# Binary-convolution block with layer norms and top-two mixture-of-experts feed-forward

A Trainium2 kernel in raw Bass, and a series of changes to it. Each change is traced through the code, then its result is given.

The kernel takes 16 images as eight pairs, two images of 64 channels on 128 partitions, and runs each engine as its own program ordered only by semaphores. The tensor engine centres each pair, convolves the signs with sign weights, and forms group variances; the scalar engine copies PSUM results out and squares the values held in `us`, and the vector engine adds the residual (`residual`), computes inverse deviations and scales tokens (`tokens`) by a `spread` of those deviations. A short routing phase then picks two experts per image, after which a loop over pairs runs `up`, `gelu`, `down` and `mixture`, followed by a second normalisation through `spread_out` and `normalise`. All eight PSUM banks of `ps` are reused many times, so each new matmul into a bank must be ordered, by its own wait or through a chain of waits, after the last read of its previous contents.

## The inputs

The reference program's inputs, by name, type and shape:

~~~text
x: float32 [16, 64, 32, 32]
L0_conv_weight: float32 [64, 3, 3, 64]
L0_ffn_Wr: float32 [64, 8]
L0_ffn_br: float32 [8]
L0_ffn_W1: float32 [8, 64, 128]
L0_ffn_b1: float32 [8, 128]
L0_ffn_W2: float32 [8, 128, 64]
L0_ffn_b2: float32 [8, 64]
L0_ffn_gamma: float32 [64]
L0_ffn_beta: float32 [64]
~~~

## The kernel

This version passes the check below. Parts that the changes do not touch are left out, as marked.

~~~python
from contextlib import ExitStack
import numpy as np
import concourse.bass as bass
from concourse import mybir
N_IMG, CH, H, W = 16, 64, 32, 32
TOK = H * W
PAIRS = N_IMG // 2
EXPERTS, FFN = 8, 128
HALF = TOK // 2
ROWS_HALF = H // 2
PW = W + 2
PADDED = (H + 2) * PW
REGIONS = 2 * PADDED
QUARTER = TOK // 4
EPS_LN = 1e-5
CAPACITY = float(-(-N_IMG * TOK * 5 // (4 * EXPERTS)))
RSTD_SCALE = 128.0
W1_SCALE = 64.0
C_CENTER, C_SUM, C_IOTA8, C_PART, C_EYE, C_ONES = 0, 128, 160, 168, 169, 185
C_LOAD = C_ONES + 128
C32 = C_LOAD + 16
C_NEGMEAN, C_SPREAD, C_ID16 = 0, 128, 640
C16 = C_ID16 + 64
GROUP = [(0, 1), (2, 3), (4, 5), (6, 7)]
GROUPS = len(GROUP)
SQ_SLOTS = 3
GROUP += [(PAIRS + p,) for p in range(PAIRS)]
GROUP_OF = {n: g for g, members in enumerate(GROUP) for n in members}
VAR_AT = {2: 0, 4: 1}
SPREAD_AT = {3: (0, 1), 5: (2, 3)}
EARLY = 4
FILL_START, FILL_CONV, FILL_SPREAD, FILL_UP, FILL_LAST = 7, 4, 17, (3, 6, 8), (6, 18)
MAGIC = float(0x5F3759DF)
ZERO_OF = [0, 1, 1, 1, 2, 2, 2, 2]
def constants():
    c = np.zeros((128, C32), np.float32)
    for b in (0, 64):
        c[b:b + 64, C_CENTER + b:C_CENTER + b + 64] = np.eye(64) - 1.0 / CH
        c[b:b + 64, C_SUM + b // 64] = 1.0 / CH
    c[:, C_IOTA8:C_IOTA8 + 8] = np.arange(8) - 8
    c[:, C_PART] = np.arange(128)
    c[0:16, C_EYE:C_EYE + 16] = np.eye(16)
    c[:, C_ONES:C_ONES + 128] = 1.0
    c[:, C_LOAD:C_LOAD + 16] = TOK / CAPACITY
    d = np.zeros((128, C16), np.float16)
    for b in (0, 64):
        d[b:b + 64, C_NEGMEAN + b:C_NEGMEAN + b + 64] = -1.0 / CH
    for j in range(4):
        for b in (0, 1):
            for part in (0, 2):
                d[32 * j + part + b, C_SPREAD + 128 * j + 64 * b:C_SPREAD + 128 * j + 64 * b + 64] = 1 / RSTD_SCALE
    d[0:64, C_ID16:C_ID16 + 64] = np.eye(64)
    return c, d
def metaformer(nc, x, conv_w, Wr, br, W1, b1, W2, b2, gamma, beta, const32, const16, out):
    F32, F16, I32, F8 = mybir.dt.float32, mybir.dt.float16, mybir.dt.int32, mybir.dt.float8e4
    ALU, ACT, AX = mybir.AluOpType, mybir.ActivationFunctionType, mybir.AxisListType
    LO, HI = slice(0, 64), slice(64, 128)
    IMG = (LO, HI)
    x_pairs = x.rearrange("(q b) c h w -> q (b c) (h w)", b=2)
    out_pairs = out.rearrange("(q b) c h w -> q (b c) (h w)", b=2)
    with ExitStack() as ctx:
        def sb(name, shape, dt=F32):
            return ctx.enter_context(nc.sbuf_tensor(name, shape, dt))
        def sem(name):
            return ctx.enter_context(nc.semaphore(name))
        xs = sb("xs", [128, PAIRS, TOK])
        us = sb("us", [128, PAIRS, TOK])
        conv16 = sb("conv16", [128, PAIRS, TOK], F16)
        split = sb("split", [128, PAIRS, 2, TOK], F16)
        signs = sb("signs", [128, PAIRS, REGIONS], F8)
# ... lines 71 to 112 left out
        top_exp = sb("top_exp", [N_IMG, 2])
        diag = sb("diag", [N_IMG, 2, 2, N_IMG])
        picks = sb("picks", [128, 2, N_IMG])
        offs = sb("offs", [1, 2, 32], I32)
        hot = sb("hot", [EXPERTS, 32])
        wden = sb("wden", [EXPERTS, 2, N_IMG])
        b1sel = sb("b1sel", [128, 32])
        b2sel = sb("b2sel", [128, PAIRS])
        ps = ctx.enter_context(nc.psum_tensor("ps", [128, 8, 512], F32))
        cen_ps = [(ps[:, b, :], ps[:, c, :]) for b, c in ((0, 1), (5, 6), (0, 1), (4, 7)) + ((0, 1),) * (PAIRS - 4)]
        conv_ps = [ps[:, b:b + 2, :] for b in (2,) * (PAIRS - 1) + (0,)]
        var_ps = ps[:, 4, :]
        spread_ps = [ps[:, b:b + 2, :] for b in (5, 5, 5, 0, 5, 2, 5, 2)]
        misc_ps = ps[:, 7, :]
        picks_ps = (ps[:, 5, 0:32], ps[:, 6, 0:32])
        b1_ps = ps[:, 4, 0:32]
        b2_ps = ps[:, 7, 112:112 + PAIRS]
        hid_ps = (ps[:, 0:2, :], ps[:, 2:4, :])
        y_ps = ps[:, 5:7, :]
        def out_spread_ps(p, h):
            return ps[:, 7, :] if p < PAIRS - 2 else ps[:, 2 * (PAIRS - 1 - p) + h, :]
        s_x0 = [sem(f"x_half_loaded{h}") for h in range(2)]
        s_x = [sem(f"x_loaded{p}") for p in range(PAIRS)]
        s_c32 = sem("const32_loaded")
        s_c16c = sem("const16_loaded")
        s_cw = sem("conv_weights_loaded")
        s_w1 = sem("w1_loaded")
        s_w2 = sem("w2_loaded")
        s_w = sem("weights_loaded")
        s_zero = sem("zeroed")
        s_zero_v = sem("rstd_columns_zeroed")
        s_cw_sign = sem("conv_weight_signs")
        s_cw_prep = sem("conv_weight_steps")
# ... lines 146 to 153 left out
        s_sign = sem("signs_done")
        s_keep = sem("centred_kept")
        s_edge = sem("edge_products")
        s_prod0 = sem("first_products_done")
        s_prod = sem("products_done")
        s_stack = [sem(f"stacked{b}") for b in range(3)]
        s_conv = sem("conv_done")
        s_c16 = sem("conv16_done")
        s_cc = sem("conv_centred")
        s_xc = sem("residual_centred")
        s_sq = sem("squares_done")
# ... lines 165 to 196 left out
        def padded(ap):
            return ap.rearrange("q (r c) -> q r c", c=PW)
# ... lines 199 to 221 left out
            def stack_signs(p, b):
                shifted = signs[IMG[b], p, 1:PADDED].rearrange("q (o n) -> q o n", o=1)\
                    .broadcast_to([64, 2, PADDED - 1])
                dst = stack[IMG[1 - b], p % 3, b, :].rearrange("q (o n) -> q o n", o=2)[:, :, 0:PADDED - 1]
                sp.dma_start(dst, shifted).then_inc(s_stack[p % 3], 16)
            def stack_own(p, b, regions):
                at = slice(PADDED * regions[0], PADDED * (regions[-1] + 1))
                sp.dma_start(stack[IMG[b], p % 3, b, at], signs[IMG[b], p, at]).then_inc(s_stack[p % 3], 16)
# ... lines 230 to 245 left out
            def split_pair(p):
                sp.wait_ge(s_ul, p + 1)
                for b in range(2):
                    sp.dma_start(split[IMG[b], p, b, :], uh[IMG[b], p % 2, :]).then_inc(s_split[p], 16)
                    sp.dma_start(split[IMG[1 - b], p, b, :], ul[IMG[b], p % 2, :]).then_inc(s_split[p], 16)
# ... lines 251 to 274 left out
        def _(pe):
            def centre(p, h):
                if p == 0:
                    pe.wait_ge(s_x0[h], 16)
                elif h == 0:
                    pe.wait_ge(s_x[p], 16)
                if p == 0 and h == 0:
                    pe.wait_ge(s_c32, 16)
                if p == 3 and h == 1:
                    pe.wait_ge(s_cw_done, 1)
                elif h == 0 and p in (2, 4):
                    pe.wait_ge(s_keep, p - 1)
                elif h == 0 and p > 4:
                    pe.wait_ge(s_keep, p)
                nc.tensor.matmul(cen_ps[p][h], c32[:, C_CENTER:C_CENTER + 128],
                                 xs[:, p, h * HALF:(h + 1) * HALF], start=True, stop=True).then_inc(s_cen, 1)
            def turn_conv_weights():
                pe.wait_ge(s_cw_ord, 6)
                pe.wait_ge(s_c16c, 16)
                tr = misc_ps[:, 0:384].bitcast(F16).rearrange("q (n o) -> q n o", o=64)
                n = 0
                for b in range(2):
                    for r in range(3):
                        for h in range(2):
                            mm = nc.tensor.transpose(tr[:, n, :], cwo[:, b, r, h, :, :].rearrange("o t i -> o (t i)"),
                                                     c16[0:64, C_ID16:C_ID16 + 64])
                            n += 1
                mm.then_inc(s_cw_tr, 1)
            def convolve(p, halves=(0, 1)):
                if 0 in halves:
                    pe.wait_ge(s_stack[p % 3], 64 * (p // 3 + 1) + (32 if p % 3 == 0 else 0))
                if p == 0:
                    pe.wait_ge(s_cw_done, 1)
                for h in halves:
                    if 1 <= p < PAIRS - 1:
                        pe.wait_ge(s_xc, 2 * (p - 1) + h + 1)
                    elif p == PAIRS - 1:
                        pe.wait_ge(s_u, 4)
                    for r in range(3):
                        for t in range(2):
                            for b in range(2):
                                rows = padded(stack[:, p % 3, b, t * PADDED:(t + 1) * PADDED])
                                at = ROWS_HALF * h + r
                                mm = nc.tensor.matmul(conv_ps[p][IMG[b], h, :], cwT[:, b, r, t, :],
                                                      rows[:, at:at + ROWS_HALF, t:t + W],
                                                      start=(r == 0 and t == 0), stop=(r == 2 and t == 1),
                                                      skip_group_check=True)
                    mm.then_inc(s_conv, 1)
            def centre_conv(p, h):
                pe.wait_ge(s_c16, 2 * p + h + 1)
                nc.tensor.matmul(conv_ps[p][:, h, :], c16[:, C_NEGMEAN:C_NEGMEAN + 128],
                                 conv16[:, p, h * HALF:(h + 1) * HALF], start=False, stop=True,
                                 skip_group_check=True).then_inc(s_cc, 1)
            def variances(g):
                pairs = len(GROUP[g])
                pe.wait_ge(s_sq, GROUP[g][-1] + 1 + (g == len(GROUP) - 1))
                if g == 0:
                    pe.wait_ge(s_keep, 4)
                else:
                    pe.wait_ge(s_vt, g)
                run = pairs * QUARTER
                for j in range(4):
                    at = j * run % TOK
                    runs = sq[:, GROUP[g][j * run // TOK] % SQ_SLOTS, at:at + run]
                    mm = nc.tensor.matmul(var_ps[32 * j:32 * j + 32, 0:run], c32[:, C_SUM:C_SUM + 32],
                                          runs, start=True, stop=True)
                mm.then_inc(s_var, 1)
            def spread(p):
                g = GROUP_OF[p]
                if p == GROUP[g][0]:
                    pe.wait_ge(s_rt, g + 1)
                if p == 0:
                    pe.wait_ge(s_keep, 2)
                elif p == 3:
                    pe.wait_ge(s_keep, PAIRS)
                elif p == 5:
                    pe.wait_ge(s_xc, 2 * (PAIRS - 1))
                else:
                    pe.wait_ge(s_u, (p + 1) // 2 * 2 - 1)
                for h in range(2):
                    if len(GROUP[g]) == 1:
                        for j in range(2):
                            q = 2 * h + j
                            mm = nc.tensor.matmul(spread_ps[p][:, h, j * QUARTER:(j + 1) * QUARTER],
                                                  c16[:, C_SPREAD + 128 * q:C_SPREAD + 128 * (q + 1)],
                                                  rstd_t[:, g % 2, 0:QUARTER], start=True, stop=True)
                    else:
                        q = 2 * (p - GROUP[g][0]) + h
                        mm = nc.tensor.matmul(spread_ps[p][:, h, :],
                                              c16[:, C_SPREAD + 128 * q:C_SPREAD + 128 * (q + 1)],
                                              rstd_t[:, g % 2, :], start=True, stop=True)
                mm.then_inc(s_sp, 1)
            def fill(n, bank=4):
                for i in range(n):
                    nc.tensor.matmul(ps[:, bank, :], zeros[:, 0:128], zeros[:], start=True, stop=True)
            pe.wait_ge(s_zero_v, 1)
            fill(FILL_START)
            for p in range(4):
                for h in range(2):
                    centre(p, h)
                if p == 0:
                    turn_conv_weights()
            fill(FILL_CONV, 2)
            for p in range(PAIRS - 2):
                convolve(p)
                if p in SPREAD_AT:
                    spread(SPREAD_AT[p][0])
                if p + 4 < PAIRS:
                    centre(p + 4, 0)
                centre_conv(p, 0)
                if p in SPREAD_AT:
                    spread(SPREAD_AT[p][1])
                centre_conv(p, 1)
                if p + 4 < PAIRS:
                    centre(p + 4, 1)
                if p in VAR_AT:
                    variances(VAR_AT[p])
            convolve(6, (0,))
            variances(2)
            convolve(6, (1,))
            centre_conv(6, 0)
            convolve(7, (0,))
            centre_conv(6, 1)
            convolve(7, (1,))
            centre_conv(7, 0)
            centre_conv(7, 1)
            spread(4)
            spread(5)
            variances(GROUPS - 1)
            fill(FILL_SPREAD, 0)
            spread(6)
            spread(7)
            fill(FILL_UP[2], 0)
            pe.wait_ge(s_ublk, 3)
            pe.wait_ge(s_w, 16 * 8)
            nc.tensor.matmul(misc_ps[0:N_IMG, 0:8], ublk[:].rearrange("q b n -> q (b n)"), wr[:],
                             start=True, stop=True).then_inc(s_route_pe, 1)
            fill(FILL_UP[0], 0)
            pe.wait_ge(s_route["weights1"], 1)
            nc.tensor.matmul(misc_ps[0:N_IMG, 8:16], c32[0:N_IMG, C_LOAD:C_LOAD + N_IMG], weight[:, 0, :],
                             start=True, stop=True).then_inc(s_route_pe, 1)
            fill(FILL_UP[1], 0)
            def picks_everywhere(i):
                pe.wait_ge(s_route["diagonals"], 2 - i)
                nc.tensor.matmul(picks_ps[i], c32[0:N_IMG, C_ONES:C_ONES + 128],
                                 diag[:, i, :, :].rearrange("q k n -> q (k n)"), start=True,
                                 stop=True).then_inc(s_route_pe, 1)
            picks_everywhere(1)
            def chosen_b1():
                pe.wait_ge(s_route["hot"], 1)
                nc.tensor.matmul(b1_ps, b1f[:], hot[:], start=True, stop=True).then_inc(s_route_pe, 1)
            def chosen_b2():
                pe.wait_ge(s_route["dense"], 2)
                for b in range(2):
                    mm = nc.tensor.matmul(b2_ps[IMG[b], :], b2f[:], wden[:, 0, b * PAIRS:(b + 1) * PAIRS],
                                          start=True, stop=True)
                mm.then_inc(s_route_pe, 1)
            def up(p, k, b):
                u = 2 * (2 * p + k) + b
                e = pe.value_load(offs[0:1, 0, k * 16 + b * PAIRS + p:k * 16 + b * PAIRS + p + 1],
                                  min_val=0, max_val=(EXPERTS - 1) * 2 * FFN)
                if k == 0:
                    pe.wait_ge(s_split[p], 64)
                if u >= 2:
                    pe.wait_ge(s_gelu, u - 1)
                table = w1s[:].rearrange("q e s f -> q (e s f)")
                for h in range(2):
                    for part in range(2):
                        mm = nc.tensor.matmul(hid_ps[b][:, h, :], table[:, bass.ds(e + part * FFN, FFN)],
                                              split[:, p, b, h * HALF:(h + 1) * HALF],
                                              start=(part == 0), stop=(part == 1))
                mm.then_inc(s_up, 1)
            def down(p, k, halves=(0, 1)):
                if 0 in halves:
                    pe.wait_ge(s_gelu, 2 * (2 * p + k) + 2)
                    pe.wait_ge(s_w2s, 4 * p + 2 * k + 2)
                    if k == 0 and p >= 1:
                        pe.wait_ge(s_z, p)
                for h in halves:
                    for b in range(2):
                        mm = nc.tensor.matmul(y_ps[IMG[b], h, :], w2sel[:, k, b, p, :],
                                              hid[:, k, b, h * HALF:(h + 1) * HALF],
                                              start=(k == 0), stop=(k == 1), skip_group_check=True)
                    mm.then_inc(s_down, 1)
            def spread_out(p, h):
                if h == 0:
                    pe.wait_ge(s_rt, GROUPS + p + 1)
                if p == 0 and h == 0:
                    pe.wait_ge(s_route["biases"], 2)
                if 1 <= p + h and p < PAIRS - 2:
                    pe.wait_ge(s_zr, 2 * p + h)
                to = out_spread_ps(p, h)
                for j in range(2):
                    q = 2 * h + j
                    mm = nc.tensor.matmul(to[:, j * QUARTER:(j + 1) * QUARTER],
                                          c16[:, C_SPREAD + 128 * q:C_SPREAD + 128 * (q + 1)],
                                          rstd_t[:, (GROUPS + p) % 2, 0:QUARTER],
                                          start=True, stop=True)
                mm.then_inc(s_sp2, 1)
            pe.wait_ge(s_w1l, 1)
            pe.wait_ge(s_route["offsets"], 1)
            last = PAIRS - 1
            for p in range(PAIRS):
                up(p, 0, 0)
                if p == 0:
                    chosen_b1()
                    picks_everywhere(0)
                up(p, 0, 1)
                if p == 0:
                    chosen_b2()
                if p >= 1:
                    down(p - 1, 1)
                up(p, 1, 0)
                if p >= 2:
                    spread_out(p - 2, 0)
                up(p, 1, 1)
                if p >= 2:
                    spread_out(p - 2, 1)
                if p < last:
                    down(p, 0)
                if 1 <= p < last:
                    variances(GROUPS + p - 1)
            down(last, 0, (0,))
            variances(GROUPS + last - 1)
            down(last, 0, (1,))
            down(last, 1)
            fill(FILL_LAST[0], 0)
            variances(GROUPS + last)
            for h in range(2):
                spread_out(last - 1, h)
            fill(FILL_LAST[1], 0)
            for h in range(2):
                spread_out(last, h)
        @block.scalar
        def _(act):
            act.dma_start(c32[:], const32).then_inc(s_c32, 16)
            act.dma_start(cw[:], conv_w).then_inc(s_cw, 16)
            act.dma_start(c16[:], const16).then_inc(s_c16c, 16)
            act.wait_ge(s_cw, 16)
            nc.scalar.activation(cws[:], cw[:], ACT.Sign).then_inc(s_cw_sign, 1)
            def centred_parts(p):
                if p != 3:
                    at = (0, 1) if p != 1 else (5, 6)
                    return [(slice(0, H), slice(0, TOK), ps[:, at[0]:at[1] + 1, :].rearrange("q h n -> q (h n)"))]
                return [(slice(h * ROWS_HALF, (h + 1) * ROWS_HALF), slice(h * HALF, (h + 1) * HALF), cen_ps[p][h])
                        for h in range(2)]
            def signs_of(p):
                act.wait_ge(s_zero, 1 + ZERO_OF[p])
                grid = padded(signs[:, p, 0:PADDED])[:, 1:1 + H, 1:1 + W]
                if p == 0:
                    for h in range(2):
                        act.wait_ge(s_cen, h + 1)
                        nc.scalar.activation(grid[:, h * ROWS_HALF:(h + 1) * ROWS_HALF, :],
                                             cen_ps[p][h].rearrange("q (r c) -> q r c", c=W), ACT.Sign,
                                             saturate=False).then_inc(s_sign0, 1)
                else:
                    act.wait_ge(s_cen, 2 * p + 2)
# ... lines 532 to 535 left out
                for rows, cols, centred in centred_parts(p):
                    keep = nc.scalar.activation(us[:, p, cols], centred, ACT.Copy)
                keep.then_inc(s_keep, 1)
            def keep_conv(p, halves=(0, 1)):
                for h in halves:
                    act.wait_ge(s_conv, 2 * p + h + 1)
                    nc.scalar.activation(conv16[:, p, h * HALF:(h + 1) * HALF], conv_ps[p][:, h, :],
                                         ACT.Copy).then_inc(s_c16, 1)
            def square(n, h=None):
                if n < PAIRS:
                    act.wait_ge(s_xc, 2 * n + 2)
                else:
                    act.wait_ge(s_z, n - PAIRS + (h or 0) + 1)
                if n >= SQ_SLOTS and not h:
                    act.wait_ge(s_var, GROUP_OF[n - SQ_SLOTS] + 1)
                at = slice(0, TOK) if h is None else slice(h * HALF, (h + 1) * HALF)
                nc.scalar.activation(sq[:, n % SQ_SLOTS, at], us[:, n % PAIRS, at], ACT.Square).then_inc(s_sq, 1)
            def token_high(p):
                act.wait_ge(s_u, p + 1)
                if p >= 2:
                    act.wait_ge(s_split[p - 2], 64)
                nc.scalar.activation(uh[:, p % 2, :], us[:, p, :], ACT.Copy).then_inc(s_uh, 1)
# ... lines 558 to 575 left out
            for n, (source, result, shift) in enumerate(((logit[:, 0, :], expo[:, 0, :], neg_top[:, 0:1]),
                                                         (logit[:, 1, :], expo[:, 1, :], neg_top[:, 1:2]),
                                                         (top_shifted[:], top_exp[:], 0.0))):
                act.wait_ge(s_route[f"shift{n + 1}"], 1)
                nc.scalar.activation(result, source, ACT.Exp, bias=shift,
                                     accum_out=total[:, n:n + 1]).then_inc(s_route_act, 1)
            nc.scalar.activation(warm[:], c32[:, C_ONES:C_ONES + 1], ACT.Gelu)
            def gelu(p, k, b):
                u = 2 * (2 * p + k) + b
                act.wait_ge(s_up, u + 1)
                if u == 0:
                    act.wait_ge(s_route["biases"], 1)
                if p >= 1:
                    act.wait_ge(s_down, 4 * (p - 1) + 2 * k + 2)
                col = k * 16 + b * PAIRS + p
                nc.scalar.activation(hid[:, k, b, :], hid_ps[b].rearrange("q h n -> q (h n)"), ACT.Gelu,
                                     bias=b1sel[:, col:col + 1], scale=1 / W1_SCALE).then_inc(s_gelu, 1)
            for p in range(PAIRS):
                gelu(p, 0, 0)
# ... lines 595 to 607 left out
        def _(pool):
# ... lines 609 to 613 left out
            def product(p):
                if p >= 3:
                    pool.wait_ge(s_sign, p)
                    pool.wait_ge(s_prod, p - 1)
                    nc.gpsimd.tensor_tensor(out=edge[:, 1:PADDED - 1], in0=signs[:, p, 0:PADDED - 2],
                                            in1=signs[:, p, 2:PADDED], op=ALU.mult).then_inc(s_edge, 1)
                pool.wait_ge(s_edge, p + 1)
                nc.gpsimd.tensor_tensor(out=signs[:, p, PADDED + 1:2 * PADDED - 1], in0=edge[:, 1:PADDED - 1],
                                        in1=signs[:, p, 1:PADDED - 1], op=ALU.mult, saturate=False).then_inc(s_prod, 1)
            def token_low(p):
                pool.wait_ge(s_uh, p + 1)
                nc.gpsimd.tensor_tensor(out=ul[:, p % 2, :], in0=us[:, p, :], in1=uh[:, p % 2, :],
                                        op=ALU.subtract).then_inc(s_ul, 1)
# ... lines 627 to 634 left out
            def select_w2(p):
                for k in range(2):
                    for b in range(2):
                        col = k * 16 + b * PAIRS + p
                        e = pool.value_load(offs[0:1, 1, col:col + 1], min_val=0, max_val=(EXPERTS - 1) * CH)
                        nc.gpsimd.tensor_tensor(out=w2sel[:, k, b, p, :], in0=table[:, bass.ds(e, CH)],
                                                in1=picks[:, k, b * PAIRS + p:b * PAIRS + p + 1].broadcast_to([128, CH]),
                                                op=ALU.mult).then_inc(s_w2s, 1)
            pool.wait_ge(s_route["offsets"], 2)
            pool.wait_ge(s_route["picks"], 1)
            pool.wait_ge(s_w2c, 4)
            select_w2(0)
# ... lines 647 to 653 left out
            def output(p, at=slice(0, TOK), half=2):
                pool.wait_ge(s_zr, 2 * p + half)
                pool.wait_ge(s_beta, p - (PAIRS - 3) + 1)
                nc.gpsimd.tensor_tensor(out=xs[:, p, at], in0=us[:, p, at], in1=xs[:, p, at],
                                        op=ALU.add).then_inc(s_o_pool, 1)
# ... lines 659 to 662 left out
        def _(dve):
# ... lines 664 to 666 left out
            def edges(p):
                if p == 0:
                    dve.wait_ge(s_sign0, 2)
                else:
                    dve.wait_ge(s_sign, p)
                if p == 1:
                    dve.wait_ge(s_prod0, 1)
                elif p >= 2:
                    dve.wait_ge(s_prod, p - 1)
                nc.vector.tensor_tensor(out=edge[:, 1:PADDED - 1], in0=signs[:, p, 0:PADDED - 2],
                                        in1=signs[:, p, 2:PADDED], op=ALU.mult).then_inc(s_edge, 1)
# ... lines 678 to 706 left out
            def step(i):
                steps[0] += 1
                i.then_inc(s_newton, 1)
                dve.wait_ge(s_newton, steps[0])
            def views(g):
                return (stat[:, i, 0:8 * len(GROUP[g]), :] for i in range(4))
# ... lines 713 to 726 left out
            def refine(g):
# ... lines 728 to 737 left out
                step(V.tensor_tensor(out=rstd_s[:, 0:n, 2:4], in0=b, in1=rstd_s[:, 0:n, 0:2], op=ALU.subtract))
                if 2 <= g <= GROUPS + 1:
                    dve.wait_ge(s_sp, GROUP[g - 2][-1] + 1)
                elif g > GROUPS + 1:
                    dve.wait_ge(s_sp2, 2 * (g - 1 - GROUPS))
                V.transpose(rstd_t[:, g % 2, 0:32 * n],
                            rstd_s[:, 0:n, :].rearrange("q a c -> q (a c)")).then_inc(s_rt, 1)
            def inverse_deviations(g):
                estimate(g)
                refine(g)
            def residual(p):
                for h in range(2):
                    half = us[:, p, h * HALF:(h + 1) * HALF]
                    dve.wait_ge(s_cc, 2 * p + h + 1)
                    nc.vector.tensor_tensor(out=half, in0=half, in1=conv_ps[p][:, h, :], op=ALU.add).then_inc(s_xc, 1)
            def tokens(p):
                dve.wait_ge(s_sp, p + 1)
                nc.vector.scalar_tensor_tensor(out=us[:, p, :], in0=us[:, p, :], scalar=1.0,
                                               in1=spread_ps[p].rearrange("q h n -> q (h n)"), op0=ALU.mult, op1=ALU.mult,
                                               accum_out=usum[:, p:p + 1]).then_inc(s_u, 1)
            order_conv_weights()
            edges(0)
            dve.wait_ge(s_edge, 1)
            nc.vector.tensor_tensor(out=signs[:, 0, PADDED + 1:2 * PADDED - 1], in0=edge[:, 1:PADDED - 1],
                                    in1=signs[:, 0, 1:PADDED - 1], op=ALU.mult, saturate=False).then_inc(s_prod0, 1)
            dve.wait_ge(s_cw_tr, 1)
            nc.vector.tensor_copy(cwT[:].rearrange("q b r t o -> q (b r t o)"),
                                  misc_ps[:, 0:384].bitcast(F16)).then_inc(s_cw_done, 1)
            for p in range(1, 3):
                edges(p)
            for p in range(PAIRS):
                if p == PAIRS - 2:
                    inverse_deviations(2)
                if p in SPREAD_AT:
                    tokens(SPREAD_AT[p][0])
                residual(p)
                if p in SPREAD_AT:
                    tokens(SPREAD_AT[p][1])
                if p in VAR_AT and p < PAIRS - 2:
                    inverse_deviations(VAR_AT[p])
                if p == 1:
                    expert_weights()
            tokens(4)
            tokens(5)
            inverse_deviations(GROUPS - 1)
            tokens(6)
            tokens(7)
            dve.wait_ge(s_u, PAIRS)
            dve.wait_ge(s_ublk, 1)
            nc.vector.tensor_copy(ublk[LO, 0, :], usum[LO, :]).then_inc(s_ublk, 1)
            nc.vector.tensor_copy(ublk[HI, 1, :], usum[HI, :]).then_inc(s_ublk, 1)
            V = nc.vector
            def then(name, i, value=1):
                i.then_inc(s_route[name], 1)
                dve.wait_ge(s_route[name], value)
            dve.wait_ge(s_route_pe, 1)
            then("logits", V.scalar_tensor_tensor(out=logit[:, 0, :], in0=misc_ps[0:16, 0:8], scalar=1.0 / TOK,
                                                  in1=brs[:], op0=ALU.mult, op1=ALU.add))
            V.tensor_reduce(neg_top[:, 0:1], logit[:, 0, :], AX.X, ALU.max, negate=True).then_inc(s_route["shift1"], 1)
            dve.wait_ge(s_route_act, 1)
            then("inverse", V.reciprocal(inverse[:, 0:1], total[:, 0:1]), 1)
            V.tensor_scalar(weight[:, 0, :], expo[:, 0, :], inverse[:, 0:1], None,
                            ALU.mult).then_inc(s_route["weights1"], 1)
            dve.wait_ge(s_route_pe, 2)
            then("relief", V.reciprocal(relief[:], misc_ps[0:16, 8:16]))
            then("scaled", V.scalar_tensor_tensor(out=logit[:, 1, :], in0=relief[:], scalar=1.0, in1=weight[:, 0, :],
                                                  op0=ALU.min, op1=ALU.mult))
            V.tensor_reduce(neg_top[:, 1:2], logit[:, 1, :], AX.X, ALU.max, negate=True).then_inc(s_route["shift2"], 1)
            dve.wait_ge(s_route_act, 2)
            V.max(top8[:], expo[:, 1, :]).then_inc(s_route["top"], 1)
            V.reciprocal(inverse[:, 1:2], total[:, 1:2]).then_inc(s_route["inverse"], 1)
            dve.wait_ge(s_route["top"], 1)
            V.max_index(top8_at[:], top8[:], expo[:, 1, :]).then_inc(s_route["top"], 1)
            dve.wait_ge(s_route["inverse"], 2)
            V.tensor_scalar(top_shifted[:], top8[:, 0:2], top8[:, 0:1], inverse[:, 1:2], ALU.subtract,
                            ALU.mult).then_inc(s_route["shift3"], 1)
            dve.wait_ge(s_route["top"], 2)
            eye = c32[0:16, C_EYE:C_EYE + 16].rearrange("q (o n) -> q o n", o=1).broadcast_to([16, 2, 16])
            V.tensor_tensor(out=diag[:, 1, :, :], in0=eye,
                            in1=top8_at[:, 0:2].rearrange("q (k o) -> q k o", o=1).broadcast_to([16, 2, 16]),
                            op=ALU.mult).then_inc(s_route["diagonals"], 1)
            dve.wait_ge(s_route_act, 3)
            then("inverse", V.reciprocal(inverse[:, 2:3], total[:, 2:3]), 3)
            V.scalar_tensor_tensor(out=diag[:, 0, :, :], in0=eye, scalar=inverse[:, 2:3],
                                   in1=top_exp[:].rearrange("q (k o) -> q k o", o=1).broadcast_to([16, 2, 16]),
                                   op0=ALU.mult, op1=ALU.mult).then_inc(s_route["diagonals"], 1)
            dve.wait_ge(s_route_pe, 3)
            V.tensor_scalar(offs[0:1, 0, :], picks_ps[1][0:1, :], float(2 * FFN), None,
                            ALU.mult).then_inc(s_route["offsets"], 1)
            V.tensor_scalar(hot[:], picks_ps[1][0:8, :], c32[0:8, C_PART:C_PART + 1], None,
                            ALU.is_equal).then_inc(s_route["hot"], 1)
            V.tensor_scalar(offs[0:1, 1, :], picks_ps[1][0:1, :], float(CH), None,
                            ALU.mult).then_inc(s_route["offsets"], 1)
            dve.wait_ge(s_route_pe, 4)
            V.tensor_copy(b1sel[:], b1_ps).then_inc(s_route["biases"], 1)
            dve.wait_ge(s_route_pe, 5)
            then("picks", V.tensor_copy(picks[:].rearrange("q k n -> q (k n)"), picks_ps[0]))
            dve.wait_ge(s_route["hot"], 1)
            then("dense", V.tensor_tensor(out=wden[:].rearrange("q k n -> q (k n)"), in0=hot[:],
                                          in1=picks[0:8, :, :].rearrange("q k n -> q (k n)"), op=ALU.mult))
            then("dense", V.tensor_tensor(out=wden[:, 0, :], in0=wden[:, 0, :], in1=wden[:, 1, :], op=ALU.add), 2)
            dve.wait_ge(s_route_pe, 6)
            then("biases", V.tensor_copy(b2sel[:], b2_ps), 2)
            def mixture(p, h=None):
                at = slice(0, TOK) if h is None else slice(h * HALF, (h + 1) * HALF)
                dve.wait_ge(s_down, 4 * p + 4 - (h == 0))
                nc.vector.scalar_tensor_tensor(out=us[:, p, at], in0=y_ps.rearrange("q h n -> q (h n)")[:, at],
                                               scalar=b2sel[:, p:p + 1], in1=us[:, p, at],
                                               op0=ALU.add, op1=ALU.add).then_inc(s_z, 1)
            def normalise(p, h):
                dve.wait_ge(s_sp2, 2 * p + h + 1)
                half = us[:, p, h * HALF:(h + 1) * HALF]
                spread = out_spread_ps(p, h)
                nc.vector.scalar_tensor_tensor(out=half, in0=half, scalar=gam[:], in1=spread,
                                               op0=ALU.mult, op1=ALU.mult).then_inc(s_zr, 1)
            def output(p, h=None):
                at = slice(0, TOK) if h is None else slice(h * HALF, (h + 1) * HALF)
                dve.wait_ge(s_zr, 2 * p + 2 - (h == 0))
                dve.wait_ge(s_res, p + 1)
                if p < PAIRS - 3:
                    nc.vector.scalar_tensor_tensor(out=xs[:, p, at], in0=us[:, p, at], scalar=bet[:],
                                                   in1=xs[:, p, at], op0=ALU.add, op1=ALU.add).then_inc(s_o, 1)
                else:
                    dve.wait_ge(s_beta, p - (PAIRS - 3) + 1)
                    nc.vector.tensor_tensor(out=xs[:, p, at], in0=us[:, p, at], in1=xs[:, p, at],
                                            op=ALU.add).then_inc(s_o, 1)
            last = PAIRS - 1
            for p in range(PAIRS):
# ... lines 866 to 872 left out
                if 1 <= p < last:
                    inverse_deviations(GROUPS + p - 1)
            estimate(GROUPS + last - 1)
            for h in range(2):
# ... lines 877 to 885 left out
_INS = ["x", "L0_conv_weight", "L0_ffn_Wr", "L0_ffn_br", "L0_ffn_W1", "L0_ffn_b1", "L0_ffn_W2", "L0_ffn_b2",
        "L0_ffn_gamma", "L0_ffn_beta"]
def kernel(**inputs):
# ... lines 889 to 894 left out
    for name, a in [(n, np.ascontiguousarray(inputs[n])) for n in _INS] + [("const32", c32), ("const16", c16)]:
        arrays[f"in_{name}"] = a
        args.append(nc.dram_tensor(f"in_{name}", a.shape, _mybir.dt.from_np(a.dtype), kind="ExternalInput").ap())
    args.append(nc.dram_tensor("out_0", (N_IMG, CH, H, W), _mybir.dt.float32, kind="ExternalOutput").ap())
# ... lines 899 to 901 left out
~~~

## The check

Each version is built for the chip and then run in the instruction-level simulator with its race detector on. The run must end, and the outputs must be finite and agree with the reference within bounds. A version can fail by a data race (a PSUM bank conflict among them), a semaphore race, a deadlock, NaN or inf, wrong values, a read of memory that it has not written, or a refusal by the build. The simulator fills memory that was never written with NaN and refuses most reads of bytes that still belong to an earlier tile.

## Change 1, to the kernel above

This one passes the check and is taken as given; a later change starts from it.

~~~diff
--- before.py
+++ after.py
@@ -27,7 +27,9 @@
 GROUP += [(PAIRS + p,) for p in range(PAIRS)]
 GROUP_OF = {n: g for g, members in enumerate(GROUP) for n in members}
 VAR_AT = {2: 0, 4: 1}
-SPREAD_AT = {3: (0, 1), 5: (2, 3)}
+SPREAD_EARLY = {4: 1}
+SPREAD_AT = {3: (0,), 5: (2, 3)}
+SPREAD_BANK = (5, 5, 5, 0, 5, 2, 5, 2)
 EARLY = 4
 FILL_START, FILL_CONV, FILL_SPREAD, FILL_UP, FILL_LAST = 7, 4, 17, (3, 6, 8), (6, 18)
 MAGIC = float(0x5F3759DF)
@@ -122,7 +124,7 @@
         cen_ps = [(ps[:, b, :], ps[:, c, :]) for b, c in ((0, 1), (5, 6), (0, 1), (4, 7)) + ((0, 1),) * (PAIRS - 4)]
         conv_ps = [ps[:, b:b + 2, :] for b in (2,) * (PAIRS - 1) + (0,)]
         var_ps = ps[:, 4, :]
-        spread_ps = [ps[:, b:b + 2, :] for b in (5, 5, 5, 0, 5, 2, 5, 2)]
+        spread_ps = [ps[:, b:b + 2, :] for b in SPREAD_BANK]
         misc_ps = ps[:, 7, :]
         picks_ps = (ps[:, 5, 0:32], ps[:, 6, 0:32])
         b1_ps = ps[:, 4, 0:32]
@@ -130,7 +132,7 @@
         hid_ps = (ps[:, 0:2, :], ps[:, 2:4, :])
         y_ps = ps[:, 5:7, :]
         def out_spread_ps(p, h):
-            return ps[:, 7, :] if p < PAIRS - 2 else ps[:, 2 * (PAIRS - 1 - p) + h, :]
+            return ps[:, 4 + 3 * (1 - h), :] if p < PAIRS - 2 else ps[:, 2 * (PAIRS - 1 - p) + h, :]
         s_x0 = [sem(f"x_half_loaded{h}") for h in range(2)]
         s_x = [sem(f"x_loaded{p}") for p in range(PAIRS)]
         s_c32 = sem("const32_loaded")
@@ -332,6 +334,8 @@
                     pe.wait_ge(s_keep, 4)
                 else:
                     pe.wait_ge(s_vt, g)
+                if GROUPS < g < GROUPS + PAIRS - 1:
+                    pe.wait_ge(s_zr, 2 * (g - GROUPS))
                 run = pairs * QUARTER
                 for j in range(4):
                     at = j * run % TOK
@@ -350,7 +354,8 @@
                 elif p == 5:
                     pe.wait_ge(s_xc, 2 * (PAIRS - 1))
                 else:
-                    pe.wait_ge(s_u, (p + 1) // 2 * 2 - 1)
+                    before = max(q for q in range(p) if SPREAD_BANK[q] == SPREAD_BANK[p])
+                    pe.wait_ge(s_u, before + 1)
                 for h in range(2):
                     if len(GROUP[g]) == 1:
                         for j in range(2):
@@ -377,16 +382,16 @@
             fill(FILL_CONV, 2)
             for p in range(PAIRS - 2):
                 convolve(p)
-                if p in SPREAD_AT:
-                    spread(SPREAD_AT[p][0])
+                if p in SPREAD_EARLY:
+                    spread(SPREAD_EARLY[p])
                 if p + 4 < PAIRS:
                     centre(p + 4, 0)
                 centre_conv(p, 0)
-                if p in SPREAD_AT:
-                    spread(SPREAD_AT[p][1])
                 centre_conv(p, 1)
                 if p + 4 < PAIRS:
                     centre(p + 4, 1)
+                for q in SPREAD_AT.get(p, ()):
+                    spread(q)
                 if p in VAR_AT:
                     variances(VAR_AT[p])
             convolve(6, (0,))
@@ -461,8 +466,8 @@
                     pe.wait_ge(s_rt, GROUPS + p + 1)
                 if p == 0 and h == 0:
                     pe.wait_ge(s_route["biases"], 2)
-                if 1 <= p + h and p < PAIRS - 2:
-                    pe.wait_ge(s_zr, 2 * p + h)
+                if h == 0 and 1 <= p < PAIRS - 2:
+                    pe.wait_ge(s_zr, 2 * p - 1)
                 to = out_spread_ps(p, h)
                 for j in range(2):
                     q = 2 * h + j
@@ -768,11 +773,11 @@
             for p in range(PAIRS):
                 if p == PAIRS - 2:
                     inverse_deviations(2)
-                if p in SPREAD_AT:
-                    tokens(SPREAD_AT[p][0])
+                if p in SPREAD_EARLY:
+                    tokens(SPREAD_EARLY[p])
                 residual(p)
-                if p in SPREAD_AT:
-                    tokens(SPREAD_AT[p][1])
+                for q in SPREAD_AT.get(p, ()):
+                    tokens(q)
                 if p in VAR_AT and p < PAIRS - 2:
                     inverse_deviations(VAR_AT[p])
                 if p == 1:
~~~

## Change 2, to the kernel above

~~~diff
--- before.py
+++ after.py
@@ -122,7 +122,7 @@
         cen_ps = [(ps[:, b, :], ps[:, c, :]) for b, c in ((0, 1), (5, 6), (0, 1), (4, 7)) + ((0, 1),) * (PAIRS - 4)]
         conv_ps = [ps[:, b:b + 2, :] for b in (2,) * (PAIRS - 1) + (0,)]
         var_ps = ps[:, 4, :]
-        spread_ps = [ps[:, b:b + 2, :] for b in (5, 5, 5, 0, 5, 2, 5, 2)]
+        spread_ps = [ps[:, b:b + 2, :] for b in (5,) * (PAIRS - 3) + (2, 5, 2)]
         misc_ps = ps[:, 7, :]
         picks_ps = (ps[:, 5, 0:32], ps[:, 6, 0:32])
         b1_ps = ps[:, 4, 0:32]
~~~

The change moves the `spread_ps` entry of pair 3 from banks 0 and 1 to banks 5 and 6, and leaves every wait as it is. Two things are to be checked: whether `spread(3)` writes banks 5 and 6 only after `tokens(2)` has read them, and whether `spread(4)` writes those banks only after `tokens(3)` has read them.

In round 5 the tensor engine issues `spread(2)`, `centre_conv(5, 0)` and `spread(3)`, and pairs 2 and 3 now share banks 5 and 6. `spread(2)` raises `s_sp` to 3, the count on which `tokens(2)` starts reading those banks. `centre_conv(5, 0)` awaits `s_c16` at 11, raised by `keep_conv` after `convolve(5)`, whose own `s_xc` waits end at `residual(4)`. `spread(3)` takes the branch `pe.wait_ge(s_keep, PAIRS)`, which counts scalar-engine copies of centred pairs. None of these counts is raised by `tokens(2)`; its count, `s_u` at 3, is not awaited here.

So the first matmul of `spread(3)` can write bank 5 while `tokens(2)` has still to read it or is reading it. The values of pair 2 can be overwritten, and the Trainium skill's page "PSUM — Partial Sum Buffer" states that two engines on one bank and quadrant at once collide.

For `spread(4)` the formula gives only `s_u` at 3, but `convolve(7)` stands earlier on that queue and awaits `s_u` at 4, after `tokens(3)`. That place is ordered; the first is the data race.

Verdict: it fails with a data race.

Result: the version failed with a data race.

~~~text
PsumBankConflict: PSUM bank conflict (core 0): DVE READ(ps) and the earlier PE WRITE(ps) both use PSUM bank 5, partitions 0-31, and nothing orders them: the earlier instruction is PE instruction #209 and engine DVE is only synchronized with PE instructions through #207. Two engines may not access one 2048-byte PSUM bank within the same 32-partition quadrant at the same time, reads included and whether or not their bytes overlap (here partitions 0-127 on PE and 0-127 on DVE): the bank is one single-ported RAM per partition and the hardware does not arbitrate. On trn2 the NEFF runs to completion and NRT reports TRAINIUM_NC_ERROR_TYPE_PSUM_COLLISION (NRT_EXEC_COMPLETED_WITH_ERR, code 1004), a colliding read can return corrupted data and a colliding Activation or DVE write is mostly dropped; measured for every pairing of a PE write, an Activation read or write and a DVE read or write in one block, clean across quadrants and across banks. Order the two with a semaphore wait, or put them on different banks. (neuron-cc's scheduler fences such pairs, in a pass concourse does not run; Tile serializes the accesses to each PSUM bank.)
[cut]
~~~

## Change 3, on top of change 1

~~~diff
--- before.py
+++ after.py
@@ -132,7 +132,7 @@
         hid_ps = (ps[:, 0:2, :], ps[:, 2:4, :])
         y_ps = ps[:, 5:7, :]
         def out_spread_ps(p, h):
-            return ps[:, 4 + 3 * (1 - h), :] if p < PAIRS - 2 else ps[:, 2 * (PAIRS - 1 - p) + h, :]
+            return ps[:, 7, :] if p < PAIRS - 2 else ps[:, 2 * (PAIRS - 1 - p) + h, :]
         s_x0 = [sem(f"x_half_loaded{h}") for h in range(2)]
         s_x = [sem(f"x_loaded{p}") for p in range(PAIRS)]
         s_c32 = sem("const32_loaded")
@@ -334,8 +334,6 @@
                     pe.wait_ge(s_keep, 4)
                 else:
                     pe.wait_ge(s_vt, g)
-                if GROUPS < g < GROUPS + PAIRS - 1:
-                    pe.wait_ge(s_zr, 2 * (g - GROUPS))
                 run = pairs * QUARTER
                 for j in range(4):
                     at = j * run % TOK
@@ -466,8 +464,8 @@
                     pe.wait_ge(s_rt, GROUPS + p + 1)
                 if p == 0 and h == 0:
                     pe.wait_ge(s_route["biases"], 2)
-                if h == 0 and 1 <= p < PAIRS - 2:
-                    pe.wait_ge(s_zr, 2 * p - 1)
+                if 1 <= p + h and p < PAIRS - 2:
+                    pe.wait_ge(s_zr, 2 * p + h)
                 to = out_spread_ps(p, h)
                 for j in range(2):
                     q = 2 * h + j
~~~

The change returns both halves of the output spreads before the last two pairs to bank 7, drops the `s_zr` wait from `variances`, and makes `spread_out` wait on `s_zr` for each half. Two things are to be checked: whether each `spread_out` into bank 7 follows the `normalise` read of the preceding half, and whether `variances` needs no `s_zr` wait for its writes to bank 4.

For pairs 0 to 5 both halves now go to bank 7. `normalise(p, h)` awaits `s_sp2` at 2p + h + 1 and adds one to `s_zr`. Before `spread_out(p, h)` exactly 2p + h halves have been spread, so `s_zr` cannot exceed 2p + h, and `pe.wait_ge(s_zr, 2 * p + h)` passes only when all of them have been read. `spread_out(0, 0)` has no earlier half; it awaits `s_route["biases"]` at 2, raised by the copy of `b2_ps`, the previous content of bank 7. Pairs 6 and 7 use banks 2, 3 and 0, 1. Each write into bank 7 follows the preceding read.

In this phase bank 4 holds only `b1_ps` and `var_ps`; no `normalise` reads it. `variances(4)` follows the copy of `b1_ps` through a closed chain: `s_route["biases"]`, `gelu`, `s_gelu`, `down`, `s_down`, `mixture(0)`, `s_z`, `square`, `s_sq`. Later groups are held by `pe.wait_ge(s_vt, g)` for the group before. `s_zr` counts reads of other banks, so `variances` loses no ordering without it.

Verdict: it passes the check.

Result: the version passed the check.

## Change 4, to the kernel above

~~~diff
--- before.py
+++ after.py
@@ -29,7 +29,7 @@
 VAR_AT = {2: 0, 4: 1}
 SPREAD_AT = {3: (0, 1), 5: (2, 3)}
 EARLY = 4
-FILL_START, FILL_CONV, FILL_SPREAD, FILL_UP, FILL_LAST = 7, 4, 17, (3, 6, 8), (6, 18)
+FILL_START, FILL_CONV, FILL_SPREAD, FILL_UP, FILL_LAST = 7, 4, 17, (3, 6, 3), (6, 18)
 MAGIC = float(0x5F3759DF)
 ZERO_OF = [0, 1, 1, 1, 2, 2, 2, 2]
 def constants():
@@ -404,7 +404,6 @@
             fill(FILL_SPREAD, 0)
             spread(6)
             spread(7)
-            fill(FILL_UP[2], 0)
             pe.wait_ge(s_ublk, 3)
             pe.wait_ge(s_w, 16 * 8)
             nc.tensor.matmul(misc_ps[0:N_IMG, 0:8], ublk[:].rearrange("q b n -> q (b n)"), wr[:],
@@ -414,12 +413,12 @@
             nc.tensor.matmul(misc_ps[0:N_IMG, 8:16], c32[0:N_IMG, C_LOAD:C_LOAD + N_IMG], weight[:, 0, :],
                              start=True, stop=True).then_inc(s_route_pe, 1)
             fill(FILL_UP[1], 0)
-            def picks_everywhere(i):
+            for i in (1, 0):
                 pe.wait_ge(s_route["diagonals"], 2 - i)
                 nc.tensor.matmul(picks_ps[i], c32[0:N_IMG, C_ONES:C_ONES + 128],
                                  diag[:, i, :, :].rearrange("q k n -> q (k n)"), start=True,
                                  stop=True).then_inc(s_route_pe, 1)
-            picks_everywhere(1)
+            fill(FILL_UP[2], 0)
             def chosen_b1():
                 pe.wait_ge(s_route["hot"], 1)
                 nc.tensor.matmul(b1_ps, b1f[:], hot[:], start=True, stop=True).then_inc(s_route_pe, 1)
@@ -478,7 +477,6 @@
                 up(p, 0, 0)
                 if p == 0:
                     chosen_b1()
-                    picks_everywhere(0)
                 up(p, 0, 1)
                 if p == 0:
                     chosen_b2()
@@ -829,13 +827,13 @@
             V.tensor_scalar(offs[0:1, 1, :], picks_ps[1][0:1, :], float(CH), None,
                             ALU.mult).then_inc(s_route["offsets"], 1)
             dve.wait_ge(s_route_pe, 4)
-            V.tensor_copy(b1sel[:], b1_ps).then_inc(s_route["biases"], 1)
-            dve.wait_ge(s_route_pe, 5)
             then("picks", V.tensor_copy(picks[:].rearrange("q k n -> q (k n)"), picks_ps[0]))
             dve.wait_ge(s_route["hot"], 1)
             then("dense", V.tensor_tensor(out=wden[:].rearrange("q k n -> q (k n)"), in0=hot[:],
                                           in1=picks[0:8, :, :].rearrange("q k n -> q (k n)"), op=ALU.mult))
             then("dense", V.tensor_tensor(out=wden[:, 0, :], in0=wden[:, 0, :], in1=wden[:, 1, :], op=ALU.add), 2)
+            dve.wait_ge(s_route_pe, 5)
+            V.tensor_copy(b1sel[:], b1_ps).then_inc(s_route["biases"], 1)
             dve.wait_ge(s_route_pe, 6)
             then("biases", V.tensor_copy(b2sel[:], b2_ps), 2)
             def mixture(p, h=None):
~~~

The change issues both picks matmuls before the `up` loop, moves and shortens one `fill`, and copies `b1sel` after the `wden` steps. Two things are to be checked: whether each `s_route_pe` count that the vector engine awaits matches the matmul whose result it then reads, and whether the later first increment of `s_route["biases"]` leaves no circular wait among `gelu`, `chosen_b1` and `chosen_b2`.

The tensor engine raises `s_route_pe` six times: logits 1, load 2, `picks_ps[1]` 3, `picks_ps[0]` 4, `chosen_b1` 5, `chosen_b2` 6. The vector engine reads the logits after 1, `misc_ps[0:16, 8:16]` after 2, `picks_ps[1]` for `offs` and `hot` after 3, `picks_ps[0]` after 4, `b1_ps` after 5 and `b2_ps` after 6. The loop `for i in (1, 0):` awaits `s_route["diagonals"]` at 1 and 2, matching the order in which `diag[:, 1, :, :]` and `diag[:, 0, :, :]` are written; neither step needs a count above 2. Every count names the matmul read after it.

`gelu(0, 0, 0)` awaits `s_route["biases"]` at 1, which needs count 5. `chosen_b1` comes after `up(0, 0, 0)`, which with u = 0 has no `s_gelu` wait, and needs `hot`, made after count 3. `up(0, 0, 1)` has u = 1 and no such wait either. `chosen_b2` needs `s_route["dense"]` at 2, and both `wden` steps now precede the wait for 5. `up(0, 1, 0)` is the first to await `s_gelu`, when 5 and 6 are already issued. No circle exists.

Verdict: it passes the check.

Result: the version passed the check.
